# A change to a kernel

A Trainium2 kernel in raw Bass. Each change is traced through the code before it is run; then its result is given, and at the end why.

## The inputs

From the reference program:

~~~python
kernel_name = 'mk_conv_seq_d4_conv_nchw512_r4_0f64cb'
~~~

The reference program's inputs, by name, type and shape:

~~~text
x: float32 [8, 128, 32, 32]
L0_conv_gn_w: float32 [128]
L0_conv_gn_b: float32 [128]
L0_conv_qkv_w: float32 [384, 128]
L0_conv_qkv_b: float32 [384]
L0_conv_proj_w: float32 [128, 128]
L0_conv_proj_b: float32 [128]
L1_conv_gamma: float32 [128]
L1_conv_beta: float32 [128]
L1_conv_w_qkv: float32 [384, 128]
L1_conv_b_qkv: float32 [384]
L1_conv_w_proj: float32 [128, 128]
L1_conv_b_proj: float32 [128]
L2_conv_gn_gamma: float32 [128]
L2_conv_gn_beta: float32 [128]
L2_conv_wq: float32 [128, 128]
L2_conv_bq: float32 [128]
L2_conv_wk: float32 [128, 128]
L2_conv_bk: float32 [128]
L2_conv_wv: float32 [128, 128]
L2_conv_bv: float32 [128]
L2_conv_wp: float32 [128, 128]
L2_conv_bp: float32 [128]
L3_conv_gamma: float32 [128]
L3_conv_beta: float32 [128]
L3_conv_wq: float32 [128, 128]
L3_conv_bq: float32 [128]
L3_conv_wk: float32 [128, 128]
L3_conv_bk: float32 [128]
L3_conv_wv: float32 [128, 128]
L3_conv_bv: float32 [128]
L3_conv_wo: float32 [128, 128]
L3_conv_bo: float32 [128]
~~~

## The kernel

This version passes the check below. Parts that the changes do not touch are left out, as marked.

~~~python
from contextlib import ExitStack
import concourse.bass as bass
from concourse import mybir
ALU = mybir.AluOpType
ACT = mybir.ActivationFunctionType
# ... lines 6 to 11 stand in the diff
HALF = 512
TILES = T // P
GROUP = 4
HEADS = 8
CH = P // HEADS
QUAD = 4
TERMS = 6
KS = TERMS * CH
KM = KS + 3
W_Q, W_K, W_V, W_GAMMA, W_BETA, W_BQ, W_BK = 0, P, 2 * P, 3 * P, 3 * P + 1, 3 * P + 2, 3 * P + 3
NG = 3 * P + 4
W_P, W_BP = NG, NG + P
NO = P + 1
def set_up_constants(nc, pool, gmat, ident, ready):
    nc.gpsimd.memset(gmat[:, :], 1.0 / GROUP).then_inc(ready, 1)
    pool.wait_ge(ready, 1)
    blocks = gmat[:, :].rearrange("p (g r) -> p g r", r=GROUP)
    nc.gpsimd.affine_select(out=blocks, in_=blocks, compare_op=ALU.is_ge, fill=0.0, base=0,
                            pattern=[[-GROUP, P // GROUP], [0, GROUP]], channel_multiplier=1).then_inc(ready, 1)
    pool.wait_ge(ready, 2)
    nc.gpsimd.affine_select(out=blocks, in_=blocks, compare_op=ALU.is_ge, fill=0.0, base=GROUP - 1,
                            pattern=[[GROUP, P // GROUP], [0, GROUP]], channel_multiplier=-1).then_inc(ready, 1)
    nc.gpsimd.memset(ident[:, :], 0.0).then_inc(ready, 1)
    pool.wait_ge(ready, 4)
    nc.gpsimd.affine_select(out=ident[:, :], in_=ident[:, :], compare_op=ALU.not_equal, fill=1.0, base=0,
                            pattern=[[-1, P]], channel_multiplier=1).then_inc(ready, 1)
class Own:
    def __init__(self, eng, sem):
        self.eng, self.sem, self.n = eng, sem, 0
    def mark(self, instruction):
        instruction.then_inc(self.sem, 1)
        self.n += 1
    def wait(self):
        self.eng.wait_ge(self.sem, self.n)
    def done(self, instruction):
        self.mark(instruction)
        self.wait()
    def drain(self):
        self.eng.sem_inc(self.sem, -self.n)
        self.n = 0
def many_heads(nc, ctx0, x, w, bv, out):
# ... lines 53 to 55 left out
    MH = UNITS // 2
    AVG, MAX1, K0, K1, Q0, Q1, V0, V1, MAX0, O0, O1 = 0, 1, 3, 4, 5, 6, 8, 9, 12, 14, 15
    PAIRS = 2 * B // 2
    CONSTS = 13
    ctx = ExitStack()
    with ctx:
        def sb(name, shape, dt=F32):
            return ctx.enter_context(nc.sbuf_tensor("h_" + name, shape, dt))
        def psum(name, shape):
            return ctx.enter_context(nc.psum_tensor("h_" + name, shape, F32))
        def sem(name):
            return ctx0.enter_context(nc.semaphore("h_" + name))
        qrep = [sb(f"qrep{i}", [P, 2, HEADS, HALF], BF16) for i in range(2)]
        krep = [sb(f"krep{i}", [P, HEADS, T], BF16) for i in range(2)]
        vT = [sb(f"vT{i}", [P, TILES, HEADS, 32]) for i in range(2)]
# ... lines 71 to 73 left out
        x_in = sb("x_in", [P, T])
        x_res = sb("x_res", [P, T])
        wg = sb("wg", [P, NG])
        wo = sb("wo", [P, NO])
        bvb = sb("bvb", [P, P])
        h = sb("h", [P, T])
        full = {"q": sb("qf", [P, T]), "k": sb("kf", [P, T])}
# ... lines 81 to 87 left out
        attn = sb("attn", [P, T])
# ... lines 89 to 99 left out
        co = sb("co", [P, 6])
        exponent = sb("exponent", [P, 1])
        s_ps = [psum(f"s{i}", [P, 2, HALF]) for i in range(2)]
        st_ps = [psum(f"st{i}", [P, HALF]) for i in range(2)]
        pv_ps = psum("pv", [P, HALF])
        misc = psum("misc", [P, HALF])
        misc_bf = misc[:, :].bitcast(BF16)
        consts = sem("consts")
# ... lines 108 to 113 left out
        misc_act = sem("misc_act")
        misc_dve = sem("misc_dve")
        misc_for_act = sem("misc_for_act")
        misc_for_dve = sem("misc_for_dve")
        stats_ready = sem("stats_ready")
        coef_ready = sem("coef_ready")
        scale_ready = sem("scale_ready")
        h_ready = sem("h_ready")
# ... lines 122 to 133 left out
        attn_ready = sem("attn_ready")
        y_ready = sem("y_ready")
        g_in = sem("g_in")
        rep_dma, load_dma, av_dma, den_dma, copy_dma, store_dma = (
            sem(n) for n in ("rep_dma", "load_dma", "av_dma", "den_dma", "copy_dma", "store_dma"))
        act_own, dve_own, pool_own = sem("act_own"), sem("dve_own"), sem("pool_own")
        block = ctx.enter_context(nc.Block())
        @block.sync
        def _(sp):
            def load_g(row, layer):
                sp.dma_start(x_in[:, :], row).then_inc(load_dma, 16)
                sp.dma_start(wg[:, :], w[layer, :, 0:NG]).then_inc(load_dma, 16)
                sp.dma_start(bvb[:, :], bv[layer, :, :].to_broadcast([P, P])).then_inc(load_dma, 16)
# ... lines 147 to 159 left out
            def gather(quad):
                sp.dma_start(den_dram[quad * QUAD:(quad + 1) * QUAD, :], av[quad][CH:P:32, :]).then_inc(av_dma, 16)
                for j in range(QUAD):
                    to = (quad * QUAD + j) * CH
# ... lines 164 to 232 left out
        def _(pool):
# ... lines 234 to 246 left out
            def split(n, which):
                pool.wait_ge(evacuated, n)
                tt, whole, (lead, middle, last) = nc.gpsimd.tensor_tensor, full[which][:, :], (parts[which][:, p, :] for p in range(3))
                own.done(tt(middle, whole, lead, ALU.subtract))
                own.done(tt(rest[:, :], whole, lead, ALU.subtract))
                own.done(tt(last, rest[:, :], middle, ALU.subtract))
                pool.sem_inc(parts_ready, 1)
            def stage_g(u):
                pool.wait_ge(coef_ready, u + 1)
                tt = nc.gpsimd.tensor_tensor
                own.done(tt(co[:, 4:5], co[:, 1:2], exponent[:, :], ALU.pow))
                own.done(tt(co[:, 2:3], co[:, 4:5], wg[:, W_GAMMA:W_GAMMA + 1], ALU.mult))
                own.done(tt(co[:, 5:6], gs[:, 0:1], co[:, 2:3], ALU.mult))
                tt(co[:, 3:4], wg[:, W_BETA:W_BETA + 1], co[:, 5:6], ALU.subtract).then_inc(scale_ready, 1)
                split(2 * u + 1, "k")
                split(2 * u + 2, "q")
            def normalise(n):
                pool.wait_ge(o_in, n)
                nc.gpsimd.tensor_tensor(attn[:, :], num[:, :], rrep[:, :], ALU.mult).then_inc(attn_ready, 1)
# ... lines 266 to 306 left out
            def coefficients(n):
                dve.wait_ge(misc_for_dve, n)
                own.done(nc.vector.tensor_copy(gs[:, :], misc[:, 0:2]))
                dve.sem_inc(misc_dve, 1)
                own.done(nc.vector.scalar_tensor_tensor(out=co[:, 0:1], in0=gs[:, 0:1], scalar=gs[:, 0:1],
                                                        in1=gs[:, 1:2], op0=ALU.mult, op1=ALU.subtract))
                nc.vector.tensor_scalar(co[:, 1:2], co[:, 0:1], -1.0, EPS, ALU.mult, ALU.add).then_inc(coef_ready, 1)
            def values(n, par, c, last=None):
                dve.wait_ge(misc_for_dve, n)
                nc.vector.tensor_tensor(
                    vT[par][:, 4 * c:4 * c + 4, :, 0:CH],
                    misc[:, :].rearrange("p (s h c) -> p s h c", s=4, h=HEADS),
                    bvb[:, :].rearrange("p (a h c) -> p a h c", a=1, h=HEADS).to_broadcast([P, 4, HEADS, CH]),
                    ALU.add).then_inc(misc_dve, 1)
# ... lines 321 to 323 left out
            def output(n, c):
                dve.wait_ge(misc_for_dve, n)
                own.done(nc.vector.scalar_tensor_tensor(
                    out=y[:, c * HALF:(c + 1) * HALF], in0=misc[:, :], scalar=wo[:, P:P + 1],
                    in1=x_res[:, c * HALF:(c + 1) * HALF], op0=ALU.add, op1=ALU.add))
                if c == 0:
                    dve.sem_inc(misc_dve, 1)
                dve.sem_inc(y_ready, 1)
            def maximum(n, unit):
                dve.wait_ge(scores_ready, n + 1)
                reduce = nc.vector.tensor_reduce(nmax[:, unit:unit + 1], s_ps[n % 2][:, :, :], AX.XY, ALU.max, negate=True)
                if unit % MH != MH - 1:
                    reduce.then_inc(max_done, 1)
                else:
                    own.done(reduce)
                    dve.sem_inc(max_done, 1)
                    dve.sem_inc(nmax_ready, 1)
# ... lines 341 to 386 left out
        def _(act):
            own = Own(act, act_own)
            def evacuate(n, which, c, hold=False):
                act.wait_ge(misc_for_act, n)
                bias = wg[:, W_BQ:W_BQ + 1] if which == "q" else wg[:, W_BK:W_BK + 1]
                cols = slice(c * HALF, (c + 1) * HALF)
                own.mark(nc.scalar.activation(full[which][:, cols], misc[:, :], ACT.Identity, bias=bias))
# ... lines 394 to 396 left out
            def normalise(c):
                cols = slice(c * HALF, (c + 1) * HALF)
                nc.scalar.activation(h[:, cols], x_in[:, cols], ACT.Identity, bias=co[:, 3:4],
                                     scale=co[:, 2:3]).then_inc(h_ready, 1)
# ... lines 401 to 403 left out
            def send_max_rows(step, th):
                own.wait()
                act.sem_inc(misc_act, 1)
                par, quad = step // 2 % 2, step % 2
# ... lines 408 to 430 left out
            with act.Fori(0, PAIRS):
                for s in range(4):
                    u, quad = s // 2, s % 2
                    base = 8 * u + 6 * quad
                    order = [MAX1, MAX0] if quad else [MAX1, K0, K1, Q0, Q1, MAX0]
                    for k in range(GROUPS):
                        g = GROUPS * s + k
                        act.wait_ge(pv_done, g + 1)
                        for j in range(QUAD):
                            n = QUAD * g + j
                            act.wait_ge(st_ready, n + 1)
                            nc.scalar.activation(probs[g % 2][:, j, :], st_ps[j % 2][:, :], ACT.Exp,
                                                 scale=1.0 / CH ** 0.5).then_inc(exp_done, 1)
# ... lines 444 to 487 left out
        def _(pe):
            def project(c, column, ready):
                nc.tensor.matmul(misc[:, :], wg[:, column:column + P], h[:, c * HALF:(c + 1) * HALF],
                                 start=True, stop=True).then_inc(ready, 1)
            def project_values(c):
                for n in range(4):
                    t = 4 * c + n
                    last = nc.tensor.matmul(misc[:, n * P:(n + 1) * P], h[:, t * P:(t + 1) * P],
                                            wg[:, W_V:W_V + P], start=True, stop=True)
                last.then_inc(misc_for_dve, 1)
            def project_output(c):
                nc.tensor.matmul(misc[:, :], wo[:, 0:P], attn[:, c * HALF:(c + 1) * HALF],
                                 start=True, stop=True).then_inc(misc_for_dve, 1)
# ... lines 501 to 505 left out
            def row_scores(n, par, quad, unit, halves=(0, 1)):
                th, head, tile = unit // MH, quad * QUAD + unit % MH // (TILES // 2), unit % (TILES // 2)
                for c in halves:
                    last = nc.tensor.matmul(s_ps[n % 2][:, c, :], qrep[par][0:KS, th, head, tile * P:(tile + 1) * P],
# ... lines 510 to 537 left out
            pe.sem_inc(stats_ready, -1)
            pe.sem_inc(misc_dve, -3)
            pe.sem_inc(h_ready, -2)
            pe.sem_inc(misc_act, -4)
# ... lines 542 to 544 left out
            with pe.Fori(0, PAIRS):
                for s in range(4):
                    u, quad = s // 2, s % 2
                    par = u
# ... lines 549 to 552 left out
                    def products(k):
                        g = GROUPS * s + k
                        pe.wait_ge(exp_done, QUAD * (g + 1))
                        if k % TILES == 0:
                            pe.wait_ge(pv_free, 2 * s + k // TILES + 1)
                        for j in range(QUAD):
                            last = nc.tensor.matmul(pv_ps[32 * j:32 * j + 32, :],
                                                    vT[par][:, k % TILES, quad * QUAD + j, :], probs[g % 2][:, j, :],
                                                    start=(k % TILES == 0), stop=(k % TILES == TILES - 1))
                        last.then_inc(pv_done, 1)
                    def in_shared_bank(k):
                        if k == MAX1:
                            if quad == 0:
                                pe.wait_ge(misc_dve, d + 1)
                            pe.wait_ge(nparts_ready, 2 * s + 1)
                            transpose_max(1)
                        elif k == MAX0:
                            if quad == 0:
                                pe.wait_ge(misc_dve, d + 3)
                            else:
                                pe.wait_ge(misc_act, a + 8)
# ... lines 574 to 577 left out
                        elif k == AVG:
                            pe.wait_ge(misc_act, a + 1)
                            pe.wait_ge(stats_ready, u + 1)
                            average()
                        elif k == K0:
                            pe.wait_ge(misc_act, a + 2)
                            pe.wait_ge(h_ready, 2 * (u + 1))
                            project(0, W_K, misc_for_act)
                        elif k == K1:
                            pe.wait_ge(misc_act, a + 3)
                            project(1, W_K, misc_for_act)
                        elif k == Q0:
                            pe.wait_ge(misc_act, a + 4)
                            project(0, W_Q, misc_for_act)
                        elif k == Q1:
                            pe.wait_ge(misc_act, a + 5)
                            project(1, W_Q, misc_for_act)
                        elif k == V0:
                            pe.wait_ge(misc_act, a + 6)
                            project_values(0)
                        elif k == V1:
                            pe.wait_ge(misc_dve, d + 2)
                            project_values(1)
                        elif k == O0:
                            pe.wait_ge(misc_act, a + 7)
                            pe.wait_ge(attn_ready, u + 1)
                            project_output(0)
                        elif k == O1:
                            pe.wait_ge(misc_dve, d + 4)
                            project_output(1)
                    def m_unit(unit, half):
                        if half == 0:
                            pe.wait_ge(max_done, UNITS * s + unit + 1)
                        row_scores(unit, mpar, mquad, unit, (half,))
                    m_unit(0, 0)
                    for k in range(GROUPS):
                        th, st = k // TILES, k % TILES
                        if st == 0:
                            pe.wait_ge(mrow_dma, 16 * (2 * s + th + 1))
                        for j in range(QUAD):
# ... lines 618 to 621 left out
                            nc.tensor.matmul(st_ps[j % 2][:, :], krep[par][0:KM, head, st * P:(st + 1) * P],
                                             qrep[par][0:KM, th, head, :],
# ... lines 624 to 627 left out
                            if j == 1:
                                m_unit(2 * k + 1, 1)
                                in_shared_bank(k)
                            if j == 2 and k >= 1:
                                products(k - 1)
                            if j == 3 and k < GROUPS - 1:
                                m_unit(2 * k + 2, 0)
                    products(GROUPS - 1)
                pe.sem_inc(mrow_dma, -16 * 8)
                pe.sem_inc(rep_ready, -2)
                pe.sem_inc(exp_done, -4 * GROUPS * QUAD)
                pe.sem_inc(max_done, -4 * UNITS)
                pe.sem_inc(pv_free, -8)
                pe.sem_inc(stats_ready, -2)
                pe.sem_inc(misc_act, -16)
                pe.sem_inc(misc_dve, -8)
                pe.sem_inc(h_ready, -4)
                pe.sem_inc(nparts_ready, -8)
                pe.sem_inc(attn_ready, -2)
            pe.wait_ge(mrow_dma, 16)
            pe.wait_ge(misc_act, 1)
            pe.wait_ge(attn_ready, 1)
# ... lines 650 to 663 stand in the diff
            return ctx.enter_context(nc.sbuf_tensor("o_" + name, shape, dt))
        def psum(name, shape):
# ... lines 666 to 681 stand in the diff
        gmat = sb("gmat", [P, P])
        ident_bf = sb("ident_bf", [P, P], BF16)
        ident = sb("ident", [P, P])
        bst = sb("bst", [P, 2, 6])
        mv = sb("mv", [P, 2])
        st2 = sb("st2", [P, 2])
        gs = sb("gs", [P, 2])
        co = sb("co", [P, 6])
        exponent = sb("exponent", [P, 1])
        nmax = sb("nmax", [P, 2])
        bias = sb("bias", [P, 2])
        rsum = sb("rsum", [P, 2])
        rinv = sb("rinv", [P, 2])
        s_ps = [psum(f"s{i}", [P, 2, HALF]) for i in range(2)]
        t_ps = [psum(f"t{i}", [P, HT, P]) for i in range(2)]
# ... lines 697 to 789 stand in the diff
                own.done(nc.vector.bn_aggr(mv[:, :], bst[:, :, :]))
                own.done(nc.vector.tensor_copy(st2[:, 0:1], mv[:, 0:1]))
                nc.vector.scalar_tensor_tensor(out=st2[:, 1:2], in0=mv[:, 0:1], scalar=mv[:, 0:1], in1=mv[:, 1:2],
                                               op0=ALU.mult, op1=ALU.add).then_inc(stats_ready, 1)
            def coefficients(n):
                dve.wait_ge(misc_for_dve, n)
                own.done(nc.vector.tensor_copy(gs[:, :], misc[:, 0:2]))
                dve.sem_inc(misc_dve, 1)
                own.done(nc.vector.scalar_tensor_tensor(out=co[:, 0:1], in0=gs[:, 0:1], scalar=gs[:, 0:1],
                                                        in1=gs[:, 1:2], op0=ALU.mult, op1=ALU.subtract))
# ... lines 800 to 808 stand in the diff
                    out=y[:, c * HALF:(c + 1) * HALF], in0=misc[:, :], scalar=wo[:, P:P + 1],
                    in1=x_res[:, c * HALF:(c + 1) * HALF], op0=ALU.add, op1=ALU.add))
                dve.sem_inc(misc_dve, 1)
                dve.sem_inc(y_ready, 1)
            def maximum(n, tile):
                dve.wait_ge(s_ready, n)
                b = tile % 2
                own.done(nc.vector.tensor_reduce(nmax[:, b:b + 1], s_ps[b][:, :, :], AX.XY, ALU.max, negate=True))
                nc.vector.tensor_scalar(bias[:, b:b + 1], nmax[:, b:b + 1], SCALE, None, ALU.mult).then_inc(bias_ready, 1)
            def divide(n, tile):
                dve.wait_ge(exp_ready, n)
                b = tile % 2
# ... lines 821 to 880 stand in the diff
                nc.scalar.activation(probs[b][:, :], s_ps[b][:, :, :], ACT.Exp, bias=bias[:, b:b + 1], scale=SCALE,
                                     accum_out=rsum[:, b:b + 1]).then_inc(exp_ready, 1)
            def products(n, c):
                act.wait_ge(pv_ready, n)
# ... lines 885 to 979 stand in the diff
                    u, tile = m // TILES, m % TILES
                    a, d = 4 * u, 5 * u
                    def in_shared_bank(slot):
                        if slot == AVG:
                            pe.wait_ge(misc_dve, d + 1)
                            pe.wait_ge(stats_ready, u + 1)
# ... lines 986 to 1044 stand in the diff
            project_output(1)
def layout(inputs):
    import numpy as np
    def column(a):
        return np.asarray(a).reshape(P, 1)
    stack, rows = [], []
    for gamma, beta, qkv_w, qkv_b, proj_w, proj_b in (
        ("L0_conv_gn_w", "L0_conv_gn_b", "L0_conv_qkv_w", "L0_conv_qkv_b", "L0_conv_proj_w", "L0_conv_proj_b"),
        ("L1_conv_gamma", "L1_conv_beta", "L1_conv_w_qkv", "L1_conv_b_qkv", "L1_conv_w_proj", "L1_conv_b_proj"),
    ):
        wqkv = np.asarray(inputs[qkv_w]).reshape(HEADS, 3, CH, P)
        bqkv = np.asarray(inputs[qkv_b]).reshape(HEADS, 3, CH)
        wq, wk = (wqkv[:, n].transpose(2, 1, 0).reshape(P, P) for n in (0, 1))
        wv = wqkv[:, 2].transpose(2, 0, 1).reshape(P, P)
        bq, bk = (bqkv[:, n].transpose(1, 0).reshape(P, 1) for n in (0, 1))
        stack.append(np.concatenate([wq, wk, wv, column(inputs[gamma]), column(inputs[beta]), bq, bk,
                                     np.asarray(inputs[proj_w]).T, column(inputs[proj_b])], axis=1))
# ... lines 1062 to 1067 left out
    ):
        a = [np.asarray(inputs[n]) for n in names]
        stack.append(np.concatenate([m.T if m.ndim == 2 else column(m) for m in a[:-1]], axis=1))
        rows.append(a[-1].reshape(1, P))
    return np.stack(stack), np.stack(rows)
def program(nc, x, w, bv, out):
    with ExitStack() as ctx:
        many_heads(nc, ctx, x, w, bv, out)
        one_head(nc, ctx, w, bv, out)
def kernel(**inputs):
# ... lines 1078 to 1080 left out
    x = np.ascontiguousarray(np.asarray(inputs["x"]).reshape(B, P, T))
    w, bv = layout(inputs)
    arrays = {"x_dram": x, "w_dram": w, "bv_dram": bv}
    nc = bacc.Bacc("TRN2", target_bir_lowering=False, num_devices=1)
    args = [nc.dram_tensor(name, a.shape, F32, kind="ExternalInput").ap() for name, a in arrays.items()]
    out = nc.dram_tensor("out_dram", (B, P, T), F32, kind="ExternalOutput").ap()
# ... lines 1087 to 1089 left out
~~~

## The check

Each version is built for the chip and then run in the instruction-level simulator with its race detector on. The run must end, and the outputs must be finite and agree with the reference within bounds. A version can fail by a data race, a semaphore race, a deadlock, NaN or inf, wrong values, a read of memory that it has not written, or a refusal by the build. The simulator fills memory that was never written with NaN and refuses most reads of bytes that still belong to an earlier tile.

## Change 1, to the kernel above

~~~diff
--- before.py
+++ after.py
@@ -6,6 +6,7 @@
 AX = mybir.AxisListType
 F32 = mybir.dt.float32
 BF16 = mybir.dt.bfloat16
+F32R = mybir.dt.float32r
 P = 128
 T = 1024
 B = 8
@@ -650,14 +651,14 @@
             project_output(0)
             pe.wait_ge(misc_dve, 1)
             project_output(1)
-def one_head(nc, ctx0, w, bv, out, x=None):
+def one_head(nc, ctx0, w, bv, out):
     EPS = 1e-6
     SCALE = float(P) ** -0.5
     HT = TILES // 2
     PAIRS = 2 * B // 2
     BODY = 2 * TILES
-    AVG, O0, K0, K1, Q0, Q1, V0, V1, O1 = (0, 0), (0, 1), (1, 1), (2, 0), (2, 1), (3, 0), (3, 1), (4, 0), (5, 0)
-    x_first = out if x is None else x
+    AVG, O0, K0, K1, Q0, Q1, O1, V0, V1 = (0, 0), (0, 1), (1, 2), (2, 2), (3, 2), (4, 2), (5, 1), (6, 1), (7, 1)
+    HI, LO = 0, 1
     ctx = ExitStack()
     with ctx:
         def sb(name, shape, dt=F32):
@@ -666,16 +667,17 @@
             return ctx.enter_context(nc.psum_tensor("o_" + name, shape, F32))
         def sem(name):
             return ctx0.enter_context(nc.semaphore("o_" + name))
-        q = [sb(f"q{i}", [P, T]) for i in range(2)]
-        k = [sb(f"k{i}", [P, T]) for i in range(2)]
-        vT = [sb(f"vT{i}", [P, TILES, P]) for i in range(2)]
+        q = [sb(f"q{i}", [P, 2, T], F32R) for i in range(2)]
+        k = [sb(f"k{i}", [P, 2, T], F32R) for i in range(2)]
+        vT = [sb(f"vT{i}", [P, 2, TILES, P], F32R) for i in range(2)]
+        full = {"q": sb("qf", [P, T]), "k": sb("kf", [P, T]), "v": sb("vf", [P, T])}
         probs = [sb(f"probs{i}", [P, T]) for i in range(2)]
-        pT = [sb(f"pT{i}", [P, TILES, HALF]) for i in range(2)]
+        pT = [sb(f"pT{i}", [P, 2, TILES, HALF], F32R) for i in range(2)]
         x_in = sb("x_in", [P, T])
         x_res = sb("x_res", [P, T])
-        wg = sb("wg", [P, NG])
+        wg = [sb(f"wg{i}", [P, NG]) for i in range(2)]
+        bvb = [sb(f"bvb{i}", [P, P]) for i in range(2)]
         wo = sb("wo", [P, NO])
-        bvb = sb("bvb", [P, P])
         h = sb("h", [P, T])
         attn = sb("attn", [P, T])
         y = sb("y", [P, T])
@@ -697,93 +699,125 @@
         pv_ps = psum("pv", [P, HALF])
         misc = psum("misc", [P, HALF])
         consts = sem("consts")
+        CONSTS = 10
+        zeros = sem("zeros")
         s_ready = sem("s_ready")
         bias_ready = sem("bias_ready")
         exp_ready = sem("exp_ready")
         p_ready = sem("p_ready")
-        t_for_act = sem("t_for_act")
-        t_for_dve = sem("t_for_dve")
-        pt_act = sem("pt_act")
-        pt_dve = sem("pt_dve")
+        t_ready = sem("t_ready")
+        hi_ready = sem("hi_ready")
+        t_free = sem("t_free")
         pv_ready = sem("pv_ready")
         attn_ready = sem("attn_ready")
         misc_act = sem("misc_act")
         misc_dve = sem("misc_dve")
         misc_for_act = sem("misc_for_act")
         misc_for_dve = sem("misc_for_dve")
+        kq_full = sem("kq_full")
+        v_full = sem("v_full")
+        kq_parts = sem("kq_parts")
+        v_parts = sem("v_parts")
         stats_ready = sem("stats_ready")
         coef_ready = sem("coef_ready")
         scale_ready = sem("scale_ready")
         h_ready = sem("h_ready")
-        loaded = sem("loaded")
+        x_dma = sem("x_dma")
+        w_dma = [sem(f"w_dma{i}") for i in range(2)]
+        o_dma = sem("o_dma")
+        x_used = sem("x_used")
+        w_used = sem("w_used")
         y_ready = sem("y_ready")
-        load_dma, store_dma = sem("load_dma"), sem("store_dma")
         act_own, dve_own, pool_own = sem("act_own"), sem("dve_own"), sem("pool_own")
         block = ctx.enter_context(nc.Block())
         @block.sync
         def _(sp):
-            def load_g(row, layer):
-                sp.dma_start(x_in[:, :], row).then_inc(load_dma, 16)
-                sp.dma_start(wg[:, :], w[layer, :, 0:NG]).then_inc(load_dma, 16)
-                sp.dma_start(bvb[:, :], bv[layer, :, :].to_broadcast([P, P])).then_inc(load_dma, 16)
-            def landed(n):
-                sp.wait_ge(load_dma, 16 * n)
-                sp.sem_inc(load_dma, -16 * n)
-                sp.sem_inc(loaded, 1)
-            load_g(x_first[0, :, :], 2)
-            landed(3)
-            sp.wait_ge(y_ready, 1)
-            sp.sem_inc(y_ready, -1)
-            load_g(x_first[1, :, :], 2)
-            sp.dma_start(x_res[:, :], x_first[B - 1, :, :]).then_inc(load_dma, 16)
-            landed(4)
+            def load_weights(par, layer):
+                sp.dma_start(wg[par][:, :], w[layer, :, 0:NG]).then_inc(w_dma[par], 16)
+                sp.dma_start(bvb[par][:, :], bv[layer, :, :].to_broadcast([P, P])).then_inc(w_dma[par], 16)
+            sp.dma_start(x_in[:, :], out[0, :, :]).then_inc(x_dma, 16)
+            load_weights(0, 2)
+            load_weights(1, 2)
+            sp.dma_start(x_res[:, :], out[B - 1, :, :]).then_inc(o_dma, 48)
+            sp.wait_ge(x_used, 1)
+            sp.sem_inc(x_used, -1)
+            sp.dma_start(x_in[:, :], out[1, :, :]).then_inc(x_dma, 16)
             with sp.Fori(0, PAIRS) as pair:
                 for u in range(2):
                     i = 2 * pair + u
+                    sp.wait_ge(w_used, u + 1)
+                    load_weights(u, ((i + 2) // B + 2) % 4)
+                    sp.wait_ge(x_used, u + 1)
+                    sp.dma_start(x_in[:, :], out[(i + 2) % B, :, :]).then_inc(x_dma, 16)
                     sp.wait_ge(y_ready, 2 * (u + 1))
-                    sp.dma_start(out[(i + B - 1) % B, :, :], y[:, :]).then_inc(store_dma, 16)
-                    load_g(out[(i + 2) % B, :, :], ((i + 2) // B + 2) % 4)
-                    sp.dma_start(x_res[:, :], out[i % B, :, :]).then_inc(load_dma, 16)
-                    sp.dma_start(wo[:, :], w[i // B + 2, :, W_P:W_P + NO]).then_inc(load_dma, 16)
-                    sp.wait_ge(store_dma, 16)
-                    sp.sem_inc(store_dma, -16)
-                    landed(5)
+                    sp.dma_start(out[(i + B - 1) % B, :, :], y[:, :]).then_inc(o_dma, 16)
+                    sp.dma_start(x_res[:, :], out[i % B, :, :]).then_inc(o_dma, 16)
+                    sp.dma_start(wo[:, :], w[i // B + 2, :, W_P:W_P + NO]).then_inc(o_dma, 16)
+                sp.sem_inc(w_used, -2)
+                sp.sem_inc(x_used, -2)
                 sp.sem_inc(y_ready, -4)
             sp.wait_ge(y_ready, 2)
-            sp.dma_start(out[B - 1, :, :], y[:, :]).then_inc(store_dma, 16)
-            sp.wait_ge(store_dma, 16)
+            sp.dma_start(out[B - 1, :, :], y[:, :]).then_inc(o_dma, 16)
+            sp.wait_ge(o_dma, 16)
         @block.gpsimd
         def _(pool):
             own = Own(pool, pool_own)
             set_up_constants(nc, pool, gmat, ident_bf, consts)
             n = 5
-            for part, value in ((exponent[:, :], -0.5), (wo[:, :], 0.0), (attn[:, :], 0.0), (vT[1][:, :, :], 0.0),
-                                (pT[1][:, :, :], 0.0)):
+            for part, value in ((exponent[:, :], -0.5), (wo[:, :], 0.0), (attn[:, :], 0.0), (vT[1][:, :, :, :].bitcast(F32), 0.0)):
                 pool.wait_ge(consts, n)
                 nc.gpsimd.memset(part, value).then_inc(consts, 1)
                 n += 1
             pool.wait_ge(consts, n)
             nc.gpsimd.tensor_scalar(ident[:, :], ident_bf[:, :], 1.0, None, ALU.mult).then_inc(consts, 1)
-            def stage_g(u):
-                pool.wait_ge(coef_ready, u + 1)
+            def coefficients(n, par):
+                pool.wait_ge(w_dma[par], 32)
+                pool.wait_ge(coef_ready, n)
                 tt = nc.gpsimd.tensor_tensor
                 own.done(tt(co[:, 4:5], co[:, 1:2], exponent[:, :], ALU.pow))
-                own.done(tt(co[:, 2:3], co[:, 4:5], wg[:, W_GAMMA:W_GAMMA + 1], ALU.mult))
+                own.done(tt(co[:, 2:3], co[:, 4:5], wg[par][:, W_GAMMA:W_GAMMA + 1], ALU.mult))
                 own.done(tt(co[:, 5:6], gs[:, 0:1], co[:, 2:3], ALU.mult))
-                tt(co[:, 3:4], wg[:, W_BETA:W_BETA + 1], co[:, 5:6], ALU.subtract).then_inc(scale_ready, 1)
-            stage_g(0)
+                tt(co[:, 3:4], wg[par][:, W_BETA:W_BETA + 1], co[:, 5:6], ALU.subtract).then_inc(scale_ready, 1)
+            def split(source, hi, lo, ready):
+                own.done(nc.gpsimd.tensor_copy(hi, source))
+                nc.gpsimd.tensor_tensor(lo, source, hi.bitcast(F32), ALU.subtract).then_inc(ready, 1)
+            def split_kq(n, operand, name, c):
+                pool.wait_ge(kq_full, n)
+                cols = slice(c * HALF, (c + 1) * HALF)
+                split(full[name][:, cols], operand[:, HI, cols], operand[:, LO, cols], kq_parts)
+            def split_v(n, par, c):
+                pool.wait_ge(v_full, n)
+                tiles = slice(c * HT, (c + 1) * HT)
+                split(full["v"][:, c * HALF:(c + 1) * HALF].rearrange("p (s c) -> p s c", s=HT),
+                      vT[par][:, HI, tiles, :], vT[par][:, LO, tiles, :], v_parts)
+            def stage_g(u, par):
+                coefficients(u + 1, par)
+                split_kq(4 * u + 1, k[par], "k", 0)
+                split_kq(4 * u + 2, k[par], "k", 1)
+                split_kq(4 * u + 3, q[par], "q", 0)
+                split_kq(4 * u + 4, q[par], "q", 1)
+                split_v(2 * u + 1, par, 0)
+                split_v(2 * u + 2, par, 1)
+            stage_g(0, 0)
+            pool.sem_inc(w_dma[0], -32)
             pool.sem_inc(coef_ready, -1)
+            pool.sem_inc(kq_full, -4)
+            pool.sem_inc(v_full, -2)
             own.drain()
             with pool.Fori(0, PAIRS):
-                stage_g(0)
-                stage_g(1)
+                stage_g(0, 1)
+                stage_g(1, 0)
+                pool.sem_inc(w_dma[0], -32)
+                pool.sem_inc(w_dma[1], -32)
                 pool.sem_inc(coef_ready, -2)
+                pool.sem_inc(kq_full, -8)
+                pool.sem_inc(v_full, -4)
                 own.drain()
         @block.vector
         def _(dve):
             own = Own(dve, dve_own)
             def statistics(n):
-                dve.wait_ge(loaded, n)
+                dve.wait_ge(x_dma, 16 * n)
                 for c in range(2):
                     own.mark(nc.vector.bn_stats(bst[:, c, :], x_in[:, c * HALF:(c + 1) * HALF]))
                 own.wait()
@@ -800,9 +834,14 @@
                 nc.vector.tensor_scalar(co[:, 1:2], co[:, 0:1], -1.0, EPS, ALU.mult, ALU.add).then_inc(coef_ready, 1)
             def values(n, par, c):
                 dve.wait_ge(misc_for_dve, n)
-                return nc.vector.tensor_tensor(
-                    vT[par][:, 4 * c:4 * c + 4, :], misc[:, :].rearrange("p (s c) -> p s c", s=4),
-                    bvb[:, :].rearrange("p (a c) -> p a c", a=1).to_broadcast([P, 4, P]), ALU.add)
+                own.done(nc.vector.tensor_tensor(
+                    full["v"][:, c * HALF:(c + 1) * HALF].rearrange("p (s c) -> p s c", s=HT),
+                    misc[:, :].rearrange("p (s c) -> p s c", s=HT),
+                    bvb[par][:, :].rearrange("p (a c) -> p a c", a=1).to_broadcast([P, HT, P]), ALU.add))
+                dve.sem_inc(misc_dve, 1)
+                dve.sem_inc(v_full, 1)
+                if c == 1:
+                    dve.sem_inc(w_used, 1)
             def output(n, c):
                 dve.wait_ge(misc_for_dve, n)
                 own.done(nc.vector.scalar_tensor_tensor(
@@ -821,60 +860,76 @@
                 own.done(nc.vector.reciprocal(rinv[:, b:b + 1], rsum[:, b:b + 1]))
                 nc.vector.tensor_scalar(probs[b][:, :], probs[b][:, :], rinv[:, b:b + 1], None,
                                         ALU.mult).then_inc(p_ready, 1)
+            def rests(m):
+                for bank in range(2):
+                    dve.wait_ge(hi_ready, 2 * m + bank + 1)
+                    to = (slice(None), slice(bank * HT, (bank + 1) * HT), slice(m % HT * P, (m % HT + 1) * P))
+                    pt = pT[m // HT % 2]
+                    nc.vector.tensor_tensor(pt[:, LO, :, :][to], t_ps[bank][:, :, :],
+                                            pt[:, HI, :, :][to].bitcast(F32), ALU.subtract).then_inc(t_free, 1)
+            nc.vector.memset(pT[1][:, HI, :, :].bitcast(F32), 0.0).then_inc(zeros, 1)
+            nc.vector.memset(pT[1][:, LO, :, :].bitcast(F32), 0.0).then_inc(zeros, 1)
             statistics(1)
             coefficients(1)
-            values(2, 0, 0).then_inc(misc_dve, 1)
-            dve.wait_ge(misc_for_dve, 3)
-            own.done(values(3, 0, 1))
-            dve.sem_inc(misc_dve, 1)
-            dve.sem_inc(y_ready, 1)
-            dve.sem_inc(loaded, -1)
-            dve.sem_inc(misc_for_dve, -3)
             maximum(1, 0)
             divide(1, 0)
-            dve.sem_inc(s_ready, -1)
-            dve.sem_inc(exp_ready, -1)
+            maximum(2, 1)
+            divide(2, 1)
+            values(2, 0, 0)
+            values(3, 0, 1)
+            statistics(2)
+            dve.sem_inc(x_dma, -32)
+            dve.sem_inc(misc_for_dve, -3)
+            dve.sem_inc(s_ready, -2)
+            dve.sem_inc(exp_ready, -2)
             own.drain()
             with dve.Fori(0, PAIRS):
                 for m in range(BODY):
                     u, tile = m // TILES, m % TILES
                     base = 5 * u
-                    if tile == 0:
-                        statistics(u + 1)
-                    maximum(m + 1, m + 1)
+                    maximum(m + 1, m + 2)
                     if tile == AVG[0]:
                         coefficients(base + 1)
+                    rests(m)
+                    if tile == O0[0]:
                         output(base + 2, 0)
+                    if tile == O1[0]:
+                        output(base + 3, 1)
                     if tile == V0[0]:
-                        values(base + 3, 1 - u, 0).then_inc(misc_dve, 1)
+                        values(base + 4, 1 - u, 0)
                     if tile == V1[0]:
-                        values(base + 4, 1 - u, 1).then_inc(misc_dve, 1)
-                    if tile == O1[0]:
-                        output(base + 5, 1)
-                    dve.wait_ge(t_for_dve, m + 1)
-                    nc.vector.tensor_copy(pT[m // HT % 2][:, HT:TILES, m % HT * P:(m % HT + 1) * P],
-                                          t_ps[1][:, :, :]).then_inc(pt_dve, 1)
-                    divide(m + 1, m + 1)
-                dve.sem_inc(loaded, -2)
+                        values(base + 5, 1 - u, 1)
+                    divide(m + 1, m + 2)
+                    if tile == TILES - 1:
+                        statistics(u + 1)
+                dve.sem_inc(x_dma, -32)
                 dve.sem_inc(misc_for_dve, -10)
                 dve.sem_inc(s_ready, -BODY)
                 dve.sem_inc(exp_ready, -BODY)
-                dve.sem_inc(t_for_dve, -BODY)
+                dve.sem_inc(hi_ready, -2 * BODY)
                 own.drain()
-            dve.wait_ge(loaded, 1)
-            dve.sem_inc(stats_ready, 1)
             output(1, 0)
             output(2, 1)
         @block.scalar
         def _(act):
+            own = Own(act, act_own)
             def normalise(c):
                 cols = slice(c * HALF, (c + 1) * HALF)
-                nc.scalar.activation(h[:, cols], x_in[:, cols], ACT.Identity, bias=co[:, 3:4],
-                                     scale=co[:, 2:3]).then_inc(h_ready, 1)
-            def evacuate(n, to, c, column):
+                own.mark(nc.scalar.activation(h[:, cols], x_in[:, cols], ACT.Identity, bias=co[:, 3:4],
+                                              scale=co[:, 2:3]))
+            def normalised():
+                normalise(0)
+                normalise(1)
+                own.wait()
+                act.sem_inc(h_ready, 1)
+                act.sem_inc(x_used, 1)
+            def evacuate(n, name, c, par):
                 act.wait_ge(misc_for_act, n)
-                nc.scalar.activation(to[:, c * HALF:(c + 1) * HALF], misc[:, :], ACT.Identity,
-                                     bias=wg[:, column:column + 1]).then_inc(misc_act, 1)
+                column = W_BK if name == "k" else W_BQ
+                own.done(nc.scalar.activation(full[name][:, c * HALF:(c + 1) * HALF], misc[:, :], ACT.Identity,
+                                              bias=wg[par][:, column:column + 1]))
+                act.sem_inc(misc_act, 1)
+                act.sem_inc(kq_full, 1)
             def exponentials(n, tile):
                 act.wait_ge(bias_ready, n)
                 b = tile % 2
@@ -885,95 +940,112 @@
                 nc.scalar.copy(attn[:, c * HALF:(c + 1) * HALF], pv_ps[:, :]).then_inc(attn_ready, 1)
             act.wait_ge(scale_ready, 1)
             act.sem_inc(scale_ready, -1)
-            normalise(0)
-            normalise(1)
-            evacuate(1, k[0], 0, W_BK)
-            evacuate(2, k[0], 1, W_BK)
-            evacuate(3, q[0], 0, W_BQ)
-            evacuate(4, q[0], 1, W_BQ)
+            normalised()
+            evacuate(1, "k", 0, 0)
+            evacuate(2, "k", 1, 0)
+            evacuate(3, "q", 0, 0)
+            evacuate(4, "q", 1, 0)
             act.sem_inc(misc_for_act, -4)
             exponentials(1, 0)
-            act.sem_inc(bias_ready, -1)
-            act.wait_ge(consts, 11)
+            exponentials(2, 1)
+            act.sem_inc(bias_ready, -2)
+            act.wait_ge(consts, CONSTS)
+            own.drain()
             with act.Fori(0, PAIRS):
                 for m in range(BODY):
                     u, tile = m // TILES, m % TILES
                     base = 4 * u
-                    exponentials(m + 1, m + 1)
-                    if tile == K1[0]:
-                        evacuate(base + 2, k[1 - u], 1, W_BK)
-                    if tile == Q1[0]:
-                        evacuate(base + 4, q[1 - u], 1, W_BQ)
-                    if tile % HT == HT - 1:
-                        products(m // HT + 1, 1 if tile < HT else 0)
-                    if tile == K0[0]:
-                        evacuate(base + 1, k[1 - u], 0, W_BK)
-                    if tile == Q0[0]:
-                        evacuate(base + 3, q[1 - u], 0, W_BQ)
-                    act.wait_ge(t_for_act, m + 1)
-                    nc.scalar.copy(pT[m // HT % 2][:, 0:HT, m % HT * P:(m % HT + 1) * P],
-                                   t_ps[0][:, :, :]).then_inc(pt_act, 1)
+                    if tile % HT == 0:
+                        products(m // HT + 1, 0 if tile < HT else 1)
+                    if tile == K0[0] + 1:
+                        evacuate(base + 1, "k", 0, 1 - u)
+                    if tile == K1[0] + 1:
+                        evacuate(base + 2, "k", 1, 1 - u)
+                    if tile == Q0[0] + 1:
+                        evacuate(base + 3, "q", 0, 1 - u)
+                    if tile == Q1[0] + 1:
+                        evacuate(base + 4, "q", 1, 1 - u)
+                    for bank in range(2):
+                        act.wait_ge(t_ready, 2 * m + bank + 1)
+                        nc.scalar.copy(pT[m // HT % 2][:, HI, bank * HT:(bank + 1) * HT, m % HT * P:(m % HT + 1) * P],
+                                       t_ps[bank][:, :, :]).then_inc(hi_ready, 1)
+                    exponentials(m + 1, m + 2)
                     if tile == AVG[0]:
                         act.wait_ge(scale_ready, u + 1)
-                        normalise(0)
-                        normalise(1)
+                        normalised()
                 act.sem_inc(bias_ready, -BODY)
                 act.sem_inc(misc_for_act, -8)
                 act.sem_inc(pv_ready, -4)
-                act.sem_inc(t_for_act, -BODY)
+                act.sem_inc(t_ready, -2 * BODY)
                 act.sem_inc(scale_ready, -2)
-            products(1, 1)
+                own.drain()
+            products(1, 0)
+            products(2, 1)
         @block.tensor
         def _(pe):
-            def project(c, column):
-                nc.tensor.matmul(misc[:, :], wg[:, column:column + P], h[:, c * HALF:(c + 1) * HALF],
+            def project(par, c, column):
+                nc.tensor.matmul(misc[:, :], wg[par][:, column:column + P], h[:, c * HALF:(c + 1) * HALF],
                                  start=True, stop=True).then_inc(misc_for_act, 1)
-            def project_values(c):
+            def project_values(par, c):
                 for n in range(4):
                     t = 4 * c + n
                     last = nc.tensor.matmul(misc[:, n * P:(n + 1) * P], h[:, t * P:(t + 1) * P],
-                                            wg[:, W_V:W_V + P], start=True, stop=True)
+                                            wg[par][:, W_V:W_V + P], start=True, stop=True)
                 last.then_inc(misc_for_dve, 1)
             def project_output(c):
                 nc.tensor.matmul(misc[:, :], wo[:, 0:P], attn[:, c * HALF:(c + 1) * HALF],
                                  start=True, stop=True).then_inc(misc_for_dve, 1)
             def average():
                 nc.tensor.matmul(misc[:, 0:2], gmat[:, :], st2[:, :], start=True, stop=True).then_inc(misc_for_dve, 1)
+            def split_product(to, stationary, moving, start=True, stop=True):
+                pairs = ((HI, HI), (HI, LO), (LO, HI))
+                for n, (a, b) in enumerate(pairs):
+                    last = nc.tensor.matmul(to, stationary(a), moving(b), start=start and n == 0,
+                                            stop=stop and n == len(pairs) - 1)
+                return last
             def scores(par, n):
                 tile = n % TILES
                 for c in range(2):
-                    last = nc.tensor.matmul(s_ps[n % 2][:, c, :], q[par][:, tile * P:(tile + 1) * P],
-                                            k[par][:, c * HALF:(c + 1) * HALF], start=True, stop=True)
+                    last = split_product(s_ps[n % 2][:, c, :],
+                                         lambda part: q[par][:, part, tile * P:(tile + 1) * P],
+                                         lambda part: k[par][:, part, c * HALF:(c + 1) * HALF])
                 last.then_inc(s_ready, 1)
             def products(half, quarter):
                 for st in (2 * quarter, 2 * quarter + 1):
-                    last = nc.tensor.matmul(pv_ps[:, :], vT[half // 2 % 2][:, st, :], pT[half % 2][:, st, :],
-                                            start=(st == 0), stop=(st == TILES - 1))
+                    last = split_product(pv_ps[:, :], lambda part: vT[half // 2 % 2][:, part, st, :],
+                                         lambda part: pT[half % 2][:, part, st, :],
+                                         start=(st == 0), stop=(st == TILES - 1))
                 if quarter == 3:
                     last.then_inc(pv_ready, 1)
-            pe.sem_inc(pt_act, 1)
-            pe.sem_inc(pt_dve, 1)
-            pe.sem_inc(attn_ready, 1)
-            pe.wait_ge(consts, 11)
+            pe.sem_inc(t_free, 2)
+            pe.wait_ge(zeros, 2)
+            pe.wait_ge(consts, CONSTS)
             pe.wait_ge(stats_ready, 1)
             average()
             pe.wait_ge(misc_dve, 1)
-            pe.wait_ge(h_ready, 2)
-            project(0, W_K)
+            pe.wait_ge(h_ready, 1)
+            project(0, 0, W_K)
             pe.wait_ge(misc_act, 1)
-            project(1, W_K)
+            project(0, 1, W_K)
             pe.wait_ge(misc_act, 2)
-            project(0, W_Q)
+            project(0, 0, W_Q)
             pe.wait_ge(misc_act, 3)
-            project(1, W_Q)
+            project(0, 1, W_Q)
+            products(3, 0)
+            products(3, 1)
+            products(3, 2)
+            products(3, 3)
+            pe.wait_ge(kq_parts, 3)
+            scores(0, 0)
+            scores(0, 1)
             pe.wait_ge(misc_act, 4)
-            scores(0, 0)
-            project_values(0)
+            project_values(0, 0)
             pe.wait_ge(misc_dve, 2)
-            project_values(1)
+            project_values(0, 1)
+            pe.sem_inc(kq_parts, -3)
             pe.sem_inc(stats_ready, -1)
             pe.sem_inc(misc_dve, -2)
-            pe.sem_inc(h_ready, -2)
+            pe.sem_inc(h_ready, -1)
             pe.sem_inc(misc_act, -4)
             with pe.Fori(0, PAIRS):
                 for m in range(BODY):
@@ -986,59 +1058,68 @@
                             average()
                         elif slot == O0:
                             pe.wait_ge(misc_dve, d + 2)
+                            pe.wait_ge(o_dma, 48 * (u + 1))
+                            pe.wait_ge(attn_ready, 2 * u + 1)
                             project_output(0)
                         elif slot == K0:
                             pe.wait_ge(misc_dve, d + 3)
-                            pe.wait_ge(h_ready, 2 * (u + 1))
-                            project(0, W_K)
+                            pe.wait_ge(h_ready, u + 1)
+                            project(1 - u, 0, W_K)
                         elif slot == K1:
                             pe.wait_ge(misc_act, a + 1)
-                            project(1, W_K)
+                            project(1 - u, 1, W_K)
                         elif slot == Q0:
                             pe.wait_ge(misc_act, a + 2)
-                            project(0, W_Q)
+                            project(1 - u, 0, W_Q)
                         elif slot == Q1:
                             pe.wait_ge(misc_act, a + 3)
-                            project(1, W_Q)
+                            project(1 - u, 1, W_Q)
+                        elif slot == O1:
+                            pe.wait_ge(misc_act, a + 4)
+                            project_output(1)
                         elif slot == V0:
-                            pe.wait_ge(misc_act, a + 4)
-                            project_values(0)
+                            pe.wait_ge(misc_dve, d + 4)
+                            project_values(1 - u, 0)
                         elif slot == V1:
-                            pe.wait_ge(misc_dve, d + 4)
-                            project_values(1)
-                        elif slot == O1:
                             pe.wait_ge(misc_dve, d + 5)
-                            project_output(1)
-                    scores((m + 1) // TILES % 2, m + 1)
+                            project_values(1 - u, 1)
+                    pe.wait_ge(p_ready, m + 1)
+                    if tile == 2:
+                        pe.wait_ge(kq_parts, a + 1)
+                    if tile == TILES - 2:
+                        pe.wait_ge(kq_parts, a + 4)
+                    scores((m + 2) // TILES % 2, m + 2)
                     in_shared_bank((tile, 0))
-                    if m % HT == 0:
-                        pe.wait_ge(pt_act, m + 1)
-                        pe.wait_ge(pt_dve, m + 1)
-                        pe.wait_ge(attn_ready, m // HT + 1)
-                    products((m // HT + 3) % 4, m % HT)
-                    in_shared_bank((tile, 1))
-                    pe.wait_ge(p_ready, m + 1)
-                    for bank, taken in ((0, pt_act), (1, pt_dve)):
-                        pe.wait_ge(taken, m + 1)
+                    for bank in range(2):
+                        pe.wait_ge(t_free, 2 * m + bank + 1)
                         for n in range(HT):
                             st = bank * HT + n
                             last = nc.tensor.transpose(t_ps[bank][:, n, :], probs[m % 2][:, st * P:(st + 1) * P], ident[:, :])
-                        last.then_inc(t_for_dve if bank else t_for_act, 1)
-                pe.sem_inc(pt_act, -BODY)
-                pe.sem_inc(pt_dve, -BODY)
+                        last.then_inc(t_ready, 1)
+                    in_shared_bank((tile, 1))
+                    if m % HT == 0:
+                        pe.wait_ge(attn_ready, m // HT + 1)
+                    if tile == HT:
+                        pe.wait_ge(v_parts, 2 * (u + 1))
+                    products((m // HT + 3) % 4, m % HT)
+                    in_shared_bank((tile, 2))
+                pe.sem_inc(t_free, -2 * BODY)
                 pe.sem_inc(attn_ready, -4)
+                pe.sem_inc(o_dma, -96)
                 pe.sem_inc(p_ready, -BODY)
+                pe.sem_inc(kq_parts, -8)
+                pe.sem_inc(v_parts, -4)
                 pe.sem_inc(stats_ready, -2)
                 pe.sem_inc(misc_dve, -10)
                 pe.sem_inc(misc_act, -8)
-                pe.sem_inc(h_ready, -4)
-            pe.wait_ge(pt_act, 1)
-            pe.wait_ge(pt_dve, 1)
+                pe.sem_inc(h_ready, -2)
+            pe.wait_ge(t_free, 2)
             pe.wait_ge(attn_ready, 1)
             for quarter in range(4):
                 products(3, quarter)
             pe.wait_ge(misc_dve, 1)
-            pe.wait_ge(stats_ready, 1)
+            pe.wait_ge(o_dma, 48)
+            pe.sem_inc(o_dma, -48)
             project_output(0)
             pe.wait_ge(misc_dve, 2)
             pe.wait_ge(attn_ready, 2)
~~~

### Trace

1. Hunks in order.
 - `F32R` is added. `one_head` loses `x`; the slot table is reordered, now with three slots per tile.
 - `q`, `k`, `vT`, `pT` become HI/LO pairs in F32R. `full` is new; `wg` and `bvb` are doubled.
 - Semaphores: `loaded`, `load_dma`, `store_dma`, `pt_act`, `pt_dve`, `t_for_*` go. `x_dma`, `w_dma[2]`, `o_dma`, `x_used`, `w_used`, `t_ready`, `hi_ready`, `t_free`, `kq_*`, `v_*`, `zeros` come.
 - SP is rewritten; Pool gains the splits; DVE gains `rests` and the memsets of `pT[1]`; ACT copies both transpose banks; PE uses three-term products and scores two tiles ahead.

2. Space and constants. Per partition: q, k, vT 16 KiB each, full 12, probs 8, pT 64, six [P, T] buffers 24, weights and small parts about 6. That is near 162 KiB, below the roughly 208 KiB usable on trn2 in the Trainium skill's SBUF page. PSUM is still 4 + 2 + 1 + 1 = 8 banks. `CONSTS = 10`: five from set-up, four memsets, one ident. The count agrees.

3. First reads. Can the prologue's `products(3, ...)` meet unwritten bytes? It reads `vT[1]` and `pT[1]`, HI and LO. Pool memsets all of `vT[1]` under `consts`; DVE memsets both parts of `pT[1]` under `zeros`. PE has `pe.wait_ge(zeros, 2)` and `pe.wait_ge(consts, CONSTS)` first. `pT[0]` is first read at m=4, after m=0..3 fill its 512 columns.

4. Operands. Matmul pairs are F32R on both sides. `rests` reads one PSUM input, `t_ps[bank]`, and one SBUF input, within the one-PSUM-input rule for VectorE on the Trainium skill's PSUM page. The Pool splits touch SBUF only. The memsets write zeros through `.bitcast(F32)`; the Trainium skill does not say that this is refused.

5. Does PE read `pT` before LO is written, with the `pt_act` and `pt_dve` waits gone? `t_free` starts at 2 and each `rests(m)` adds 2. At m=4 bank 1 waits for 10 = 2 + 8, so `rests(0..3)` are done before `products` reads `pT[0]`. HI precedes LO by `hi_ready`. In reverse, ACT writes `pT[1]` at m=4 only after `t_ready` 9, which follows the m=3 products in PE order. Each `t_ps` bank goes PE, ACT, DVE, PE by semaphores, so no bank has two users. At the wrap 34 - 32 = 2.

6. Score pipeline. `p_ready` enters at 2. Trip m waits for m+1, meaning tile m is exponentiated and divided, so `s_ps[m % 2]` is free for `scores(m+2)`. ACT overwrites `probs[m % 2]` only after both of trip m's `t_ready` counts, thus after the transposes. At the end 18 - 16 = 2. At m=14 and m=15 the parity is 0, as `(m+2)//TILES%2` requires.

7. Shared bank. `misc_dve` enters at 3 - 2 = 1. u=0: AVG waits 1, O0 2, K0 3; K1, Q0, Q1, O1 wait `misc_act` 1 to 4; V0 waits `misc_dve` 4, V1 5. Increments are one coefficient, two outputs and two values, so it reaches 6 = d+1 for u=1, and 11 - 10 = 1 at the end. DVE's numbers base+1..+5 follow PE's order AVG, O0, O1, V0, V1. ACT evacuates K0 at tile 2, after PE's tile 1 slot; Q1 at tile 5, before O1 needs `a + 4`. No cycle shows.

8. Split parts. `kq_parts` enters at 4 - 3 = 1, the q half 1 left over. At m=2 the wait for 1 covers q tile 4. At m=6 the wait for 4 covers k0, k1, q0 before `scores(8)`. At m=10 and 14 the waits are 5 and 8; then 9 - 8 = 1. `full["k"]` is rewritten at tile 2, after the previous tile 6 wait proved its split; `full["q"]` half 1 is rewritten at tile 5, after the tile 2 wait. `v_parts` waits 2 at m=4 and 4 at m=12; `full["v"]` is rewritten at tile 6 or later. Pool writes `vT[1]` at u=0 tiles 6 and 7, its last reader being m=3; `k[1]` was last read at m=13 of the trip before.

9. PV bank and attn. `pv_ready` enters at 1; ACT waits 1, 2, 3, 4 at m=0, 4, 8, 12. PE at those trips waits for `attn_ready` 1, 2, 3, 4 before restarting `pv_ps`. O0 waits `2 * u + 1`, the column half 0 copy; O1 at tile 5 follows the m=4 wait for half 1. This closes.

10. Weights. `w_used` is 1 after the prologue. SP's u=0 wait for 1 permits reloading set 0; the wait for 2 follows V1 on set 1; 3 - 2 = 1. Does a reload meet a late reader? V1's values come after all four evacuations (`misc_act`), after Pool's gamma and beta reads, and after PE's products. New weights are seen through Pool's `w_dma` 32, then `scale_ready`, `h_ready`, PE, and so DVE's `bvb` read. Pool's -32 may follow new increments, but its next wait is after its own decrement and needs both new DMAs in full.

11. x. The second x DMA follows `x_used` 1, so the waits for 16 and 32 each name complete transfers. In the loop `statistics(u+1)` at tile 7 waits for the load that SP issued after `normalised` in tile 0. `x_dma` drops by 32 per trip and `x_used` by 2; any later increment of `x_used` only adds before SP's own next wait.

12. Output. `o_dma` is 48 from the first x_res. PE waits 48, SP adds three DMAs after `y_ready` 2, PE waits 96, SP adds 48 more, and PE subtracts 96, leaving 48. Three DMAs share one semaphore, the hazard that the Trainium skill's DMA page warns of, but each wait needs every increment issued so far. That wait, through `misc_for_dve`, also orders y reuse, x_res and the wo reads.

13. Is DRAM read before its store lands, since SP itself no longer waits for stores in the loop? `out[0]` is stored at i=1 and reloaded at i=6. PE's `o_dma` waits at i=2 and later precede later outputs and the `y_ready` that SP waits for. `out[7]`'s identity store at i=0 precedes its load at i=5, and its next store is at i=8. The last store: PE's -48 comes before `project_output(0)`, hence before `y_ready` 2, so SP's wait for 16 can be met only by the final store.

14. Own counters. ACT's `normalise` marks are followed by `own.wait()`, and every evacuation is `done`, so no increment is pending at `own.drain()`. Pool's hi copy is `done` before lo reads it, as the Trainium skill's GPSIMD page demands of dependent Pool work.

15. Values. hi·hi + hi·lo + lo·hi omits only lo·lo. The layer and row indices follow item i+2 for loads and i-1 for stores.

16. Forecast: no fault found. The riskiest access is PE's read of LO in `pT`, closed by `pe.wait_ge(t_free, 2 * m + bank + 1)`; the F32 memsets behind F32R operands leave some doubt about the build.

Verdict before the run: it passes the check (chance of passing: 82 in 100).

### Result

The version passed the check.

## Why change 1 passed

A near version failed with a semaphore race:

~~~text
SemaphoreRace: Pool (I-3501) waits for semaphore $163 o_w_dma >= 64, which can be met by SP (I-3294) (incremented it to 80), SP (I-3299) (incremented it to 64) and also by SP (I-3349) (incremented it to 80), SP (I-3354) (incremented it to 96): on hardware the wait may pass after either.
~~~

From that version to this one:

~~~diff
--- before.py
+++ after.py
@@ -724,5 +724,5 @@
         h_ready = sem("h_ready")
         x_dma = sem("x_dma")
-        w_dma = sem("w_dma")
+        w_dma = [sem(f"w_dma{i}") for i in range(2)]
         o_dma = sem("o_dma")
         x_used = sem("x_used")
@@ -734,6 +734,6 @@
         def _(sp):
             def load_weights(par, layer):
-                sp.dma_start(wg[par][:, :], w[layer, :, 0:NG]).then_inc(w_dma, 16)
-                sp.dma_start(bvb[par][:, :], bv[layer, :, :].to_broadcast([P, P])).then_inc(w_dma, 16)
+                sp.dma_start(wg[par][:, :], w[layer, :, 0:NG]).then_inc(w_dma[par], 16)
+                sp.dma_start(bvb[par][:, :], bv[layer, :, :].to_broadcast([P, P])).then_inc(w_dma[par], 16)
             sp.dma_start(x_in[:, :], out[0, :, :]).then_inc(x_dma, 16)
             load_weights(0, 2)
@@ -772,5 +772,5 @@
             nc.gpsimd.tensor_scalar(ident[:, :], ident_bf[:, :], 1.0, None, ALU.mult).then_inc(consts, 1)
             def coefficients(n, par):
-                pool.wait_ge(w_dma, 32 * n)
+                pool.wait_ge(w_dma[par], 32)
                 pool.wait_ge(coef_ready, n)
                 tt = nc.gpsimd.tensor_tensor
@@ -799,7 +799,6 @@
                 split_v(2 * u + 1, par, 0)
                 split_v(2 * u + 2, par, 1)
-            pool.wait_ge(w_dma, 64)
             stage_g(0, 0)
-            pool.sem_inc(w_dma, -32)
+            pool.sem_inc(w_dma[0], -32)
             pool.sem_inc(coef_ready, -1)
             pool.sem_inc(kq_full, -4)
@@ -809,5 +808,6 @@
                 stage_g(0, 1)
                 stage_g(1, 0)
-                pool.sem_inc(w_dma, -64)
+                pool.sem_inc(w_dma[0], -32)
+                pool.sem_inc(w_dma[1], -32)
                 pool.sem_inc(coef_ready, -2)
                 pool.sem_inc(kq_full, -8)
~~~

Two weight loads can be in flight at once, each made of two DMAs that finish independently, so the wait for them could most easily have broken. In this version `then_inc(w_dma[par], 16)` gives each set its own semaphore, and `pool.wait_ge(w_dma[par], 32)` is met only by that set's `wg` and `bvb` loads. A set is reloaded after `w_used`, and Pool subtracts 32 before it waits on that set again.

The near version sent all weight loads to one `w_dma` and waited for `32 * n`. Its message names `o_w_dma >= 64` and two pairs of SP increments that can meet it: I-3294 and I-3299, or I-3349 and I-3354. Likely the wait is the one in `stage_g(1, 0)`. The count enters the loop at 32 and the two reloads bring 32 each, so increments of set 1's reload can stand in for set 0's. The message does not say which set each instruction loads.

The rule behind the message: a wait must not be open to an increment that it does not count, unless that increment is ordered after the wait or after the increments that it counts. The Trainium skill's DMA page agrees: one semaphore per in-flight slot, as the later DMA's early completions can fill the count.

On a chip Pool could then have read stale gamma and beta; not run.

The trace in hindsight. The forecast was right. Step 10 decided it: the per-set wait for 32 "needs both new DMAs in full", and Pool's own subtraction precedes its next wait.

Step 2 is false in "six [P, T] buffers 24": beside `full` and `probs` the code has five (`x_in`, `x_res`, `h`, `attn`, `y`), 20 KiB, so the sum is near 158 KiB.

Step 15 is false in "follow item i+2 for loads": that holds for `x_in`, `wg` and `bvb`, while `x_res` loads `out[i % B]` and `wo` loads `w[i // B + 2]`.

Step 14 overstates the GPSIMD page: it asks for a wait where a Pool instruction reads partitions that a different core wrote, while in `split` both instructions cover the same partitions, so each core reads back its own.

The result settles step 16's doubt whether the build accepts the F32 memsets behind F32R operands. Step 16 named `pT` as the riskiest access; the near version's fault lay in the weight loads. No step rested on left-out lines.

To carry over. When a change double-buffers DMA loads, check, where two loads which can be in flight together count on one semaphore, that each wait counts both, or that the load it does not count is ordered after the wait or after the increments it counts.
